# A change to a kernel

A Trainium2 kernel in raw Bass. Each change is traced through the code before it is run; then its result is given, and at the end why.

## The inputs

The reference program's inputs, by name, type and shape:

~~~text
L0_attn_a_x: float32 [16, 256, 128]
L0_attn_a_W_qkv: float32 [128, 6144]
L0_attn_a_W_out: float32 [1024, 128]
L0_attn_b_w_kv_down: float32 [128, 128]
L0_attn_b_w_kv_up: float32 [128, 2048]
L0_attn_b_w_q: float32 [128, 1024]
L0_attn_b_w_out: float32 [1024, 128]
L0_ffn_Wg: float32 [128, 8]
L0_ffn_bg: float32 [8]
L0_ffn_W1: float32 [8, 128, 256]
L0_ffn_b1: float32 [8, 256]
L0_ffn_W2: float32 [8, 256, 128]
L0_ffn_b2: float32 [8, 128]
L0_ffn_gamma: float32 [128]
L0_ffn_beta: float32 [128]
L1_attn_a_Wq: float32 [128, 128]
L1_attn_a_bq: float32 [128]
L1_attn_a_Wk: float32 [128, 128]
L1_attn_a_bk: float32 [128]
L1_attn_a_Wv: float32 [128, 128]
L1_attn_a_bv: float32 [128]
L1_attn_a_Wo: float32 [128, 128]
L1_attn_a_bo: float32 [128]
L1_attn_a_Whel: float32 [16, 64, 8]
L1_attn_a_bhel: float32 [16, 64]
L1_attn_b_Wv: float32 [128, 128]
L1_attn_b_Wo: float32 [128, 128]
L1_attn_b_Wg: float32 [16, 128]
L1_attn_b_Wb: float32 [16, 128]
L1_ffn_gate_w: float32 [8, 128]
L1_ffn_shared_gate: float32 [256, 128]
L1_ffn_shared_up: float32 [256, 128]
L1_ffn_shared_down: float32 [128, 256]
L1_ffn_r_gate: float32 [8, 256, 128]
L1_ffn_r_up: float32 [8, 256, 128]
L1_ffn_r_down: float32 [8, 128, 256]
~~~

## The kernel

This version passes the check below. Parts that the changes do not touch are left out, as marked.

~~~python
# ... lines 1 to 4 stand in the diff
BF16 = mybir.dt.bfloat16
I32 = mybir.dt.int32
ACT = mybir.ActivationFunctionType
ALU = mybir.AluOpType
AX = mybir.AxisListType
P = 128
BATCH = 16
SEQ = 256
TOK = BATCH * SEQ
TILES = TOK // P
HEADS = 16
PAIRS = HEADS // 2
STEPS = PAIRS * BATCH
TRI = 3 * P
EXPERTS = 8
CELLS = TILES * EXPERTS
U32 = mybir.dt.uint32
NEG = -3.0e38
def reached(eng, sem, count):
    if not isinstance(count, int) or count > 0:
        eng.wait_ge(sem, count)
# ... lines 26 to 50 left out
    def sb(self, name, shape, dt=F32):
        return self.ctx.enter_context(self.nc.sbuf_tensor(f"{self.name}_{name}", shape, dt))
    def bank(self, name, shape=(P, 512), dt=F32):
        return self.ctx.enter_context(self.nc.psum_tensor(f"{self.name}_{name}", list(shape), dt))
    def sem(self, name):
        s = self.nc.alloc_semaphore(f"{self.name}_{name}")
        self.sems.append(s)
        return s
# ... lines 59 to 67 left out
        def sb(name, shape, dt=F32):
            return ctx.enter_context(nc.sbuf_tensor(name, shape, dt))
        self.X = sb("X", [P, TILES, P])
        self.XN = sb("XN", [P, TILES, P])
        self.XNT = sb("XNT", [P, TOK])
        self.ident = sb("ident", [P, P])
        self.ident16 = sb("ident16", [P, P], BF16)
        self.future16 = sb("future16", [P, P], BF16)
class Routing:
    ROW = P + 1
    ROW2 = P + 2
    def __init__(self, nc, ctx):
        def sb(name, shape, dt=F32):
            return ctx.enter_context(nc.sbuf_tensor(name, shape, dt))
        self.tiles = TILES + EXPERTS - 1
        self.tiles2 = 2 * TILES + EXPERTS - 1
        self.ones = sb("rt_ones", [P, P])
        self.before = sb("rt_before", [P, P])
        self.same = sb("rt_same", [P, EXPERTS])
        self.earlier = sb("rt_earlier", [P, 2, CELLS])
# ... lines 88 to 90 left out
        self.token = sb("rt_token", [P, 2, TILES])
        self.slots = [nc.dram_tensor(f"rt_slots{i}", (self.tiles * P, self.ROW), F32).ap() for i in range(2)]
        self.slots2 = [nc.dram_tensor(f"rt_pairs{i}", (self.tiles2 * P, self.ROW2), F32).ap() for i in range(2)]
        self.back = nc.dram_tensor("rt_back", (2 * TOK + self.tiles2 * P, P), F32).ap()
def load_and_constants(nc, sh, rt, empty, x):
    with Phase(nc, "ld") as ph:
        loaded, zeroed, made = ph.sem("loaded"), ph.sem("zeroed"), ph.sem("made")
        filled, same_ok, spread, cut = (ph.sem(x) for x in ("filled", "same_ok", "spread", "cut"))
        with nc.Block() as block:
            @block.sync
            def _(sp):
                sp.dma_start(sh.X[:], x.rearrange("b (h p) c -> p (b h) c", p=P)).then_inc(loaded, 16)
                sp.wait_ge(loaded, 16)
            @block.gpsimd
            def _(pool):
                nc.gpsimd.memset(sh.ident[:], 0.0).then_inc(zeroed, 1)
# ... lines 107 to 116 left out
                nc.gpsimd.memset(rt.ones[:], 1.0).then_inc(filled, 1)
                nc.gpsimd.memset(rt.before[:], 1.0).then_inc(filled, 1)
# ... lines 119 to 140 left out
            def _(dve):
# ... lines 142 to 145 left out
                for c in range(2):
                    nc.vector.tensor_copy(rt.earlier[:, c, :].rearrange("p (t e) -> p t e", e=EXPERTS),
                                          rt.same[:].unsqueeze(1).broadcast_to([P, TILES, EXPERTS])).then_inc(spread, 1)
# ... lines 149 to 166 left out
def tile_statistics(nc, dve, st, src, stats):
    with dve.Fori(0, TILES // 8) as m:
        for i in range(8):
            t = 8 * m + i
            nc.vector.bn_stats(st[:, bass.ds(t, 1), :].rearrange("p a s -> p (a s)"),
                               src[:, bass.ds(t, 1), :].rearrange("p a c -> p (a c)")).then_inc(stats, 1)
    dve.wait_ge(stats, TILES)
def layernorm(nc, sh, name):
    G = TILES // 4
    with Phase(nc, name) as ph:
        st, mean, rstd, work = ph.sb("st", [P, TILES, 6]), ph.sb("mean", [P, TILES]), ph.sb("rstd", [P, TILES]), \
            ph.sb("work", [P, 7, TILES])
        turned = ph.bank("turned", (P, 4, 512))
        stats, chain, sqrt_in, sqrt_done = ph.sem("stats"), ph.sem("chain"), ph.sem("sqrt_in"), ph.sem("sqrt_done")
# ... lines 181 to 206 left out
def lookahead_attention(nc, sh, rt, empty, W_qkv, W_out):
    D = 64
    SCALE = D ** -0.5
    with Phase(nc, "aa") as ph:
# ... lines 211 to 229 left out
        look_mm, term_mm, score_mm, su_mm, turned, out_mm, y_mm = (
            ph.sem(x) for x in ("look_mm", "term_mm", "score_mm", "su_mm", "turned", "out_mm", "y_mm"))
        th_look_ok, th_su_ok, exp_ok, heads_ok = (ph.sem(x) for x in ("th_look_ok", "th_su_ok", "exp_ok", "heads_ok"))
        look_ok, term_ok, gated_ok, minus_ok, inv_ok, prob_ok, probT_ok, added = (
# ... lines 234 to 236 left out
        with nc.Block() as block:
# ... lines 238 to 430 left out
            def _(dve):
# ... lines 432 to 440 left out
                def gate(n, h):
# ... lines 442 to 496 left out
def latent_attention(nc, sh, hw, w_down, w_up, w_q, w_out):
    SCALE = 64 ** -0.5
    HD = HEADS * 64
    CHUNKS = TOK // 512
    with Phase(nc, "ab") as ph:
# ... lines 502 to 518 left out
        with nc.Block() as block:
            @block.sync
            def _(sp):
# ... lines 522 to 524 left out
                for p in turns(sp, PAIRS):
# ... lines 526 to 530 left out
                    sp.dma_start(wo[:], w_out[bass.ds(p * P, P), :]).then_inc(wo_in, 16)
                hw.load(sp, hel_zeroed, hel_loaded)
            @block.gpsimd
            def _(pool):
                def stage(n, k):
                    reached(pool, projected, 2 * (n - 1))
                    nc.gpsimd.tensor_copy(xs[:, k, :], latT[:, bass.ds((n % BATCH) * SEQ, SEQ)]).then_inc(staged, 1)
# ... lines 538 to 554 left out
                pool.wait_ge(lat_ok, CHUNKS)
                skewed(pool, STEPS, 2, body)
            @block.tensor
            def _(pe):
# ... lines 559 to 607 left out
                def output(n):
# ... lines 609 to 614 left out
                    ins.then_inc(y_mm, 1)
# ... lines 616 to 635 left out
                pe.wait_ge(lat_ok, CHUNKS)
                skewed(pe, STEPS, 3, body)
            @block.scalar
            def _(act):
                def keep(n, k, j):
                    act.wait_ge(projected, 2 * n + j + 1)
                    if j == 0:
                        reached(act, score_mm, 2 * n - 2)
                        nc.scalar.activation(qkv[:, k, 0:2, :].rearrange("p i s -> p (i s)"), proj[:, 0, :],
                                             ACT.Copy).then_inc(kept, 1)
                    else:
                        reached(act, out_mm, n - 1)
                        nc.scalar.activation(qkv[:, k, 2, :], proj[:, 1, 0:SEQ], ACT.Copy).then_inc(kept, 1)
                def exps(n, h):
                    act.wait_ge(low_ok, 2 * n + h + 1)
                    reached(act, turned, 2 * n + h - 1)
                    for t, (a, b) in enumerate(((0, P), (P, TRI))):
                        nc.scalar.activation(prob[:, h, a:b], ps_score[:, h, a:b], ACT.Exp, bias=low[:, h, t:t + 1],
                                             accum_out=total[:, h, t:t + 1]).then_inc(exp_ok, 1)
# ... lines 655 to 664 left out
                for c in range(CHUNKS):
                    act.wait_ge(lat_mm, c + 1)
                    nc.scalar.activation(latT[:, c * 512:(c + 1) * 512], proj[:, c % 2, :], ACT.Copy).then_inc(lat_ok, 1)
                skewed(act, STEPS, 1, body)
            @block.vector
            def _(dve):
# ... lines 671 to 676 left out
                def invert(n, h):
                    dve.wait_ge(exp_ok, 2 * (2 * n + h) + 2)
# ... lines 679 to 688 left out
                def add(n):
                    dve.wait_ge(y_mm, n + 1)
                    x = sh.X[:, bass.ds((n % BATCH) * 2, 2), :]
                    nc.vector.tensor_tensor(x, x, ps_out[:, 1, 0:SEQ].rearrange("p (t c) -> p t c", t=2),
                                            ALU.add).then_inc(added, 1)
# ... lines 694 to 697 left out
                    if o:
                        invert(n - 2, 1)
                    if a:
                        maximum(n - 1, 0)
                        maximum(n - 1, 1)
                    if o:
                        keep_turned(n - 2, 0)
                        keep_turned(n - 2, 1)
                    if a:
                        invert(n - 1, 0)
                    if y:
                        add(n - 3)
                skewed(dve, STEPS, 3, body)
# ... lines 711 to 722 stand in the diff
            "logit", "hit", "first", "second", "gate", "spot"))
        m1, m2, best, e = (ph.sb(x, [P, TILES]) for x in ("m1", "m2", "best", "e"))
        gateT = ph.sb("gateT", [E, TOK])
        amount = ph.sb("amount", [P, 2, P])
        padded = ph.sb("padded", [P, E], I32)
        prod = ph.sb("prod", [P, E, E])
        ends, base = ph.sb("ends", [P, E]), ph.sb("base", [P, E])
# ... lines 730 to 750 stand in the diff
        st, mean, rstd, work = ph.sb("st", [P, TILES, 6]), ph.sb("mean", [P, TILES]), ph.sb("rstd", [P, TILES]), \
# ... lines 752 to 757 stand in the diff
            @block.sync
            def _(sp):
# ... lines 760 to 798 stand in the diff
                    pool.wait_ge(home_ok, i + 1)
                    for j in range(lo, hi):
                        pool.wait_ge(y_ok, j + 1)
                        nc.gpsimd.indirect_dma_start(
# ... lines 803 to 812 stand in the diff
                for t in range(TILES):
# ... lines 814 to 849 stand in the diff
                        pe.wait_ge(arrived[part_of(j)], 16)
                    nc.tensor.transpose(ps_t[:, j % 2, 0:P], xin[:, j, 2:P + 2], sh.ident[:]).then_inc(x_mm, 1)
                def up(j):
                    owners[j] = nc.tensor.value_load(owner[0:1, j:j + 1], min_val=0, max_val=E - 1)
                    pe.wait_ge(x_ok, j + 1)
                    nc.tensor.matmul(ps_up[:, j % 2, 0:F], xT[:, j % 2, :],
                                     w1[:, bass.ds(owners[j], 1), :].rearrange("p a c -> p (a c)"),
                                     start=True, stop=True).then_inc(up_mm, 1)
                def turn_h(j):
                    pe.wait_ge(bias_ok, j + 1)
                    for i in range(2):
                        ins = nc.tensor.transpose(ps_h[:, j % 2, i * P:(i + 1) * P], hid[:, j % 2, i * P:(i + 1) * P],
                                                  sh.ident[:])
                    ins.then_inc(h_mm, 1)
                def lower(j):
                    pe.wait_ge(h_ok, j + 1)
                    reached(pe, y_ok, j - 1)
                    for i in range(2):
                        ins = nc.tensor.matmul(
                            ps_y[:, j % 2, 0:P], hidT[:, j % 2, i * P:(i + 1) * P],
# ... lines 870 to 878 stand in the diff
                    if 0 <= n - 3 < ROUTED:
                        turn_h(n - 3)
                    if 0 <= n - 4 < ROUTED:
                        lower(n - 4)
                    if 0 <= n - 1 < ROUTED:
                        up(n - 1)
# ... lines 885 to 903 stand in the diff
                    nc.scalar.activation(xT[:, j % 2, :], ps_t[:, j % 2, 0:P], ACT.Copy).then_inc(x_ok, 1)
                def relu(j):
                    act.wait_ge(h_mm, j + 1)
                    reached(act, y_mm, j - 1)
                    nc.scalar.activation(hidT[:, j % 2, :], ps_h[:, j % 2, 0:F], ACT.Relu).then_inc(h_ok, 1)
                for n in range(ROUTED + 3):
                    if n < ROUTED:
                        keep_x(n)
                    if 0 <= n - 3 < ROUTED:
                        relu(n - 3)
            @block.vector
            def _(dve):
                wide = [P, TILES, E]
                count = [0]
                def then(ins):
                    count[0] += 1
                    ins.then_inc(chain, 1)
                    dve.wait_ge(chain, count[0])
                def choose(onehot, top):
                    then(nc.vector.tensor_reduce(top[:], logit[:], AX.X, ALU.max))
                    then(nc.vector.tensor_tensor(hit[:], logit[:], top[:].unsqueeze(2).broadcast_to(wide), ALU.is_equal))
                    then(nc.vector.tensor_tensor(hit[:], hit[:], rt.prefer[:].unsqueeze(1).broadcast_to(wide), ALU.mult))
                    then(nc.vector.tensor_reduce(best[:], hit[:], AX.X, ALU.max))
                    then(nc.vector.tensor_tensor(onehot[:], hit[:], best[:].unsqueeze(2).broadcast_to(wide), ALU.is_equal))
                dve.wait_ge(wl, 48)
                dve.wait_ge(logit_mm, 1)
                then(nc.vector.tensor_tensor(logit[:], ps_t[:, 0, 0:CELLS].rearrange("p (t e) -> p t e", e=E),
                                             bgb[:].unsqueeze(1).broadcast_to(wide), ALU.add))
                choose(first, m1)
# ... lines 933 to 944 stand in the diff
                then(nc.vector.tensor_tensor(prod[:], padded[:].unsqueeze(1).broadcast_to([P, E, E]), rt.upto[:], ALU.mult))
                then(nc.vector.tensor_reduce(ends[:], prod[:], AX.X, ALU.add))
                then(nc.vector.tensor_tensor(base[:], ends[:], padded[:], ALU.subtract))
                then(nc.vector.tensor_tensor(spot[:], ps_t[:, 0, 0:CELLS].rearrange("p (t e) -> p t e", e=E),
                                             base[:].unsqueeze(1).broadcast_to(wide), ALU.add))
                then(nc.vector.tensor_tensor(logit[:], spot[:], first[:], ALU.mult))
                then(nc.vector.tensor_tensor(spot[:], spot[:], second[:], ALU.mult))
                then(nc.vector.tensor_reduce(place[:, 0, :], logit[:], AX.X, ALU.add))
                then(nc.vector.tensor_reduce(place[:, 1, :], spot[:], AX.X, ALU.add))
                nc.vector.tensor_copy(slot[:], place[:]).then_inc(slot_ok, 1)
                dve.wait_ge(weights_ok, 1)
                then(nc.vector.tensor_tensor(first[:], first[:], weight1.unsqueeze(2).broadcast_to(wide), ALU.mult))
# ... lines 957 to 971 stand in the diff
                    reached(dve, h_mm, j - 1)
                    nc.vector.tensor_tensor(hid[:, j % 2, :], ps_up[:, j % 2, 0:F],
                                            b1b[:, bass.ds(e_, 1), :].rearrange("p a c -> p (a c)"), ALU.add
                                            ).then_inc(bias_ok, 1)
                def keep_y(j):
                    dve.wait_ge(y_mm, j + 1)
# ... lines 978 to 996 stand in the diff
            def _(dve):
                dve.wait_ge(stats, TILES)
                row_statistics(nc, dve, st, mean, rstd, work, chain2, sqrt_in, sqrt_done)
                with dve.Fori(0, TILES // 8) as m:
                    for i in range(8):
                        t = 8 * m + i
                        a, x = (buf[:, bass.ds(t, 1), :].rearrange("p a c -> p (a c)") for buf in (acc, sh.X))
                        nc.vector.scalar_tensor_tensor(out=a, in0=a, scalar=mean[:, bass.ds(t, 1)], in1=gam[:],
                                                       op0=ALU.subtract, op1=ALU.mult).then_inc(centred, 1)
                    for i in range(8):
                        t = 8 * m + i
                        a, x = (buf[:, bass.ds(t, 1), :].rearrange("p a c -> p (a c)") for buf in (acc, sh.X))
# ... lines 1009 to 1015 left out
def routed_mixture(nc, sh, ew, rt, slots, name, gate_w):
    E, F = EXPERTS, 256
    CHUNKS = TOK // 512
    ROUTED = rt.tiles
    PARTS = ((0, 4), (4, 16), (16, ROUTED))
    with Phase(nc, name) as ph:
        wg = ph.sb("wg", [P, E])
        logit, hit, chosen, spot = (ph.sb(x, [P, TILES, E]) for x in ("logit", "hit", "chosen", "spot"))
        top, best, score, e = (ph.sb(x, [P, TILES]) for x in ("top", "best", "score", "e"))
        amount = ph.sb("amount", [P, 2, P])
# ... lines 1026 to 1029 left out
        slot = ph.sb("slot", [P, TILES], U32)
# ... lines 1031 to 1033 left out
        xr = ph.sb("xr", [P, TILES, rt.ROW])
        xin = ph.sb("xin", [P, ROUTED, rt.ROW])
# ... lines 1036 to 1038 left out
        ps_g, ps_u, ps_y, ps_t = (ph.bank(x, (P, 2, 512)) for x in ("ps_g", "ps_u", "ps_y", "ps_t"))
        (wl, logit_mm, chain, exp_in, exp_ok, chosen_ok, amount_mm, amount_ok, spot_mm, slot_ok, owner_ok, scaled,
         sent, up_mm, th_ok, gu_ok, hid_ok, down_mm, acc_ok) = (ph.sem(x) for x in (
             "wl", "logit_mm", "chain", "exp_in", "exp_ok", "chosen_ok", "amount_mm", "amount_ok", "spot_mm", "slot_ok",
             "owner_ok", "scaled", "sent", "up_mm", "th_ok", "gu_ok", "hid_ok", "down_mm", "acc_ok"))
        (home_ok, x_mm, x_ok, both_mm, rth_ok, rgu_ok, rhid_ok, h_mm, h_ok, y_mm, y_ok, summed) = (
            ph.sem(x) for x in ("home_ok", "x_mm", "x_ok", "both_mm", "rth_ok", "rgu_ok", "rhid_ok", "h_mm", "h_ok",
                                "y_mm", "y_ok", "summed"))
        returned = [ph.sem(f"returned{i}") for i in range(4)]
        marked = ph.sem("marked")
        arrived = [ph.sem(f"arrived{i}") for i in range(len(PARTS))]
        fetched = [ph.sem(f"fetched{i}") for i in range(4)]
        def part_of(j):
            return next(i for i, (lo, hi) in enumerate(PARTS) if lo <= j < hi)
        with nc.Block() as block:
            @block.sync
            def _(sp):
                with nc.allow_non_contiguous_dma("the router has a thousand weights"):
                    sp.dma_start(wg[:], gate_w.rearrange("e h -> h e")).then_inc(wl, 16)
                sp.wait_ge(sent, 16 * TILES)
                tiled = slots.rearrange("(j p) c -> p j c", p=P)
                for i, (lo, hi) in enumerate(PARTS):
                    sp.dma_start(xin[:, lo:hi, :], tiled[:, lo:hi, :]).then_inc(arrived[i], 16)
                for i in range(4):
                    sp.wait_ge(returned[i], 16 * len(range(i, ROUTED, 4)))
                back = rt.back[0:TOK, :].rearrange("(t p) c -> p t c", p=P)
                for i in range(4):
                    sp.dma_start(sh.XN[:, 8 * i:8 * i + 8, :], back[:, 8 * i:8 * i + 8, :]).then_inc(fetched[i], 16)
            @block.gpsimd
            def _(pool):
                nc.gpsimd.tensor_copy(xr[:, :, 0], rt.token[:, 0, :]).then_inc(marked, 1)
                pool.wait_ge(marked, 1)
                pool.wait_ge(slot_ok, 1)
                for t in range(TILES):
# ... lines 1073 to 1075 left out
                    ).then_inc(sent, 16)
                for i, (lo, hi) in enumerate(PARTS):
                    pool.wait_ge(arrived[i], 16)
                    nc.gpsimd.tensor_copy(home[:, lo:hi], xin[:, lo:hi, 0]).then_inc(home_ok, 1)
                    pool.wait_ge(home_ok, i + 1)
                    for j in range(lo, hi):
                        pool.wait_ge(y_ok, j + 1)
# ... lines 1083 to 1086 left out
            def _(pe):
                def up(c):
                    for j in range(2):
# ... lines 1090 to 1093 left out
                        ins.then_inc(up_mm, 1)
# ... lines 1095 to 1108 left out
                pe.wait_ge(chosen_ok, 1)
                cells = chosen[:].rearrange("p t e -> p (t e)")
# ... lines 1111 to 1113 left out
                ins.then_inc(amount_mm, 1)
                nc.tensor.matmul(ps_t[:, 0, 0:CELLS], rt.before[:], cells, start=True, stop=False)
                pe.wait_ge(amount_ok, 1)
# ... lines 1117 to 1121 left out
                ins.then_inc(spot_mm, 1)
# ... lines 1123 to 1127 left out
                def turn_x(j):
                    if j == PARTS[part_of(j)][0]:
                        pe.wait_ge(arrived[part_of(j)], 16)
                    nc.tensor.transpose(ps_t[:, j % 2, 0:P], xin[:, j, 1:P + 1], sh.ident[:]).then_inc(x_mm, 1)
                def both(j):
                    owners[j] = nc.tensor.value_load(owner[0:1, j:j + 1], min_val=0, max_val=E - 1)
                    pe.wait_ge(x_ok, j + 1)
# ... lines 1135 to 1140 left out
                def turn_h(j):
# ... lines 1142 to 1145 left out
                    ins.then_inc(h_mm, 1)
                def lower(j):
                    pe.wait_ge(h_ok, j + 1)
# ... lines 1149 to 1154 left out
                    ins.then_inc(y_mm, 1)
                pe.wait_ge(owner_ok, 1)
                pe.wait_ge(hid_ok, 2 * CHUNKS)
                pe.wait_ge(acc_ok, CHUNKS)
# ... lines 1159 to 1168 left out
            def _(act):
                act.wait_ge(exp_in, 1)
                nc.scalar.activation(e[:], top[:], ACT.Exp, scale=-1.0).then_inc(exp_ok, 1)
                act.wait_ge(amount_mm, 1)
                nc.scalar.activation(amount[:].rearrange("p a c -> p (a c)"), ps_t[:, 1, 0:2 * P],
                                     ACT.Copy).then_inc(amount_ok, 1)
                for c in range(CHUNKS):
                    for j in range(2):
                        act.wait_ge(up_mm, 2 * c + j + 1)
# ... lines 1178 to 1204 left out
            def _(dve):
                wide = [P, TILES, E]
                count = [0]
                def then(ins):
                    count[0] += 1
                    ins.then_inc(chain, 1)
                    dve.wait_ge(chain, count[0])
# ... lines 1212 to 1287 left out
        def sb(name):
            return ctx.enter_context(nc.sbuf_tensor(name, [P, 18, P], F32))
        self.gate, self.up, self.down = sb("gateT"), sb("upT"), sb("downT")
def load_experts(nc, sh, ew, shared_gate, shared_up, shared_down, r_gate, r_up, r_down):
    with Phase(nc, "ew") as ph:
# ... lines 1293 to 1295 left out
        loaded = [ph.sem(f"loaded{m}") for m in range(3)]
# ... lines 1297 to 1325 left out
        def sb(name, shape):
            return ctx.enter_context(nc.sbuf_tensor(f"hw_{name}", shape, F32))
# ... lines 1328 to 1331 left out
        self.bias = sb("bias", [P, PAIRS, 2])
# ... lines 1333 to 1362 left out
def helical_attention(nc, sh, hw):
    HD, HX = 8, 64
    TURNS = STEPS // 2
    UNITS = 4
# ... lines 1367 to 1370 left out
    with Phase(nc, "la") as ph:
        woT = ph.sb("woT", [P, P])
        bias, bob, bvb = hw.bias, hw.bob, hw.bvb
# ... lines 1374 to 1451 left out
        with Phase(nc, "lm") as ps:
            KINDS = 4
            GROUP = 4
# ... lines 1455 to 1490 left out
            GROUPS = BATCH // GROUP
            LANDED = 16 * 3 * MOVES // 2
            with nc.Block() as block:
# ... lines 1494 to 1524 left out
                def _(pool):
                    def values(o, k):
# ... lines 1527 to 1625 left out
                def _(act):
# ... lines 1627 to 1635 left out
                    def exps(a, u):
                        act.wait_ge(low_ok, UNITS * a + u + 1)
                        reached(act, turned, UNITS * (a - 1) + u + 1)
                        for c in range(2):
                            nc.scalar.activation(prob[:, u, c, :], ps_score[:, u, c * SEQ:(c + 1) * SEQ], ACT.Exp,
                                                 bias=low[:, u, c:c + 1]).then_inc(exp_ok, 1)
# ... lines 1642 to 1717 left out
        with Phase(nc, "lo") as ps:
# ... lines 1719 to 1721 left out
            log_ok, inv_ok, normed, y_mm, shifted, added, moved, moved_too = (ps.sem(x) for x in (
# ... lines 1723 to 1771 left out
def token_projection(nc, sh, name, src, w, bias):
    CH = TOK // 512
    with Phase(nc, name) as ps:
        bank, ps_y = ps.bank("bank", (P, 2, 512)), ps.bank("ps_y", (P, 2, 512))
        srcT = ps.sb("srcT", [P, 2, 512])
        turned, kept, y_mm, biased, added = (ps.sem(x) for x in ("turned", "kept", "y_mm", "biased", "added"))
# ... lines 1778 to 1810 left out
def delta_attention(nc, sh, Wv, Wo, Wg, Wb):
# ... lines 1812 to 1815 left out
    BLOCKS = SEQ // STEP
    QUARTERS = 4
    RUN = BLOCKS // QUARTERS
    CHUNK = 8
    CHUNKS = BLOCKS // CHUNK
    WIDE = BATCH * HD
    CH = TOK // 512
    with Phase(nc, "da") as ph:
        betaT, vT = (ph.sb(x, [P, TOK + SLOT]) for x in ("betaT", "vT"))
        gateT = ph.sb("gateT", [P, TOK])
# ... lines 1826 to 1935 left out
        with Phase(nc, "dr") as ps:
            by_block = [t.rearrange("p (b n i) -> p b n i", b=BATCH, i=STEP) for t in (
                rT[:], betaT[:, 1:TOK + 1], vT[:, 1:TOK + 1], sh.XN[:].rearrange("p t c -> p (t c)"))]
            keys, writes, v_next, values = by_block
# ... lines 1940 to 1959 left out
            FIRST = (0, 3, 5)
            def later(q, j):
                lo = FIRST[j]
# ... lines 1963 to 2100 left out
        with Phase(nc, "do") as ps:
            bank = ps.bank("bank", (P, 2, 512))
            y_mm, added = (ps.sem(x) for x in ("y_mm", "added"))
# ... lines 2104 to 2132 left out
        sh = Shared(nc, ctx)
        rt = Routing(nc, ctx)
# ... lines 2135 to 2173 left out
~~~

## The check

Each version is built for the chip and then run in the instruction-level simulator with its race detector on. The run must end, and the outputs must be finite and agree with the reference within bounds. A version can fail by a data race, a semaphore race, a deadlock, NaN or inf, wrong values, a read of memory that it has not written, or a refusal by the build. The simulator fills memory that was never written with NaN and refuses most reads of bytes that still belong to an earlier tile.

## Change 1, to the kernel above

~~~diff
--- before.py
+++ after.py
@@ -1,4 +1,5 @@
 from contextlib import ExitStack
+import itertools
 import concourse.bass as bass
 from concourse import mybir
 F32 = mybir.dt.float32
@@ -711,12 +712,23 @@
 def top2_mixture(nc, sh, rt, slots, name, Wg, bg, W1, b1, W2, b2, gamma, beta):
     E, F = EXPERTS, 256
     CHUNKS = TOK // 512
-    ROUTED = rt.tiles2
+    DENSE = 12
+    SENT = TILES - DENSE
+    UNITS = DENSE // 4 * E
+    RING = 8
+    GROUPS = DENSE // 4
+    BIASED = [(c, 0) for c in range(GROUPS, CHUNKS)] + [(c, E * c + 9) for c in range(GROUPS)]
+    WHEN = list(itertools.accumulate((least for c, least in BIASED), lambda a, least: max(a + 1, least), initial=10))[1:]
+    ROUTED = 2 * SENT + E - 1
     PARTS = ((0, 4), (4, 20), (20, ROUTED))
     with Phase(nc, name) as ph:
         wg = ph.sb("wg", [P, E])
         bgb = ph.sb("bgb", [P, E])
         w1, b1b = ph.sb("w1", [P, E, F]), ph.sb("b1b", [P, E, F])
+        b1T = ph.sb("b1T", [P, E, 2])
+        hT = ph.sb("hT", [P, 2, 2, 512])
+        ring = ph.sb("ring", [P, RING, 4, P])
+        weight = ph.sb("weight", [P, 2, TILES])
         w2, b2s = ph.sb("w2", [P, E, 2, P]), ph.sb("b2s", [E, P])
         gam, bet = ph.sb("gam", [P, P]), ph.sb("bet", [P, P])
         logit, hit, first, second, gate, spot = (ph.sb(x, [P, TILES, E]) for x in (
@@ -730,21 +742,22 @@
         place, slot = ph.sb("place", [P, 2, TILES]), ph.sb("slot", [P, 2, TILES], U32)
         past, passed = ph.sb("past", [1, ROUTED, E]), ph.sb("passed", [1, ROUTED])
         owner = ph.sb("owner", [1, ROUTED], I32)
-        xr = ph.sb("xr", [P, 2, TILES, rt.ROW2])
+        xr = ph.sb("xr", [P, 2, SENT, rt.ROW2])
         xin = ph.sb("xin", [P, ROUTED, rt.ROW2])
         home = ph.sb("home", [P, ROUTED], U32)
         xT, hid, hidT, yout = ph.sb("xT", [P, 2, P]), ph.sb("hid", [P, 2, F]), ph.sb("hidT", [P, 2, F]), \
             ph.sb("yout", [P, 4, P])
-        weight1, weight2 = xr[:, 0, :, 1], xr[:, 1, :, 1]
+        weight1, weight2 = weight[:, 0, :], weight[:, 1, :]
         acc = sh.XN
-        both = xin[:].rearrange("p j c -> p (j c)")[:, 0:2 * TOK].rearrange("p (k t c) -> p k t c", k=2, c=P)
+        both = xin[:].rearrange("p j c -> p (j c)")[:, 0:2 * SENT * P].rearrange("p (k t c) -> p k t c", k=2, c=P)
         ps_t, ps_up, ps_h, ps_y = (ph.bank(x, (P, 2, 512)) for x in ("ps_t", "ps_up", "ps_h", "ps_y"))
         (loaded, wl, logit_mm, chain, exp_in, exp_ok, gate_ok, gateT_mm, gateT_ok, b2_mm, b2_ok, copied, marked, chosen_ok,
          amount_mm, amount_ok, spot_mm, weights_ok, slot_ok, owner_ok, sent, home_ok, x_mm, x_ok, up_mm, bias_ok, h_mm,
-         h_ok, y_mm, y_ok, paired, added) = (ph.sem(x) for x in (
+         h_ok, y_mm, y_ok, paired, added, w1_in, w2_in, dense_h, dense_relu, dense_y, dense_kept, summed_up) = (ph.sem(x) for x in (
              "loaded", "wl", "logit_mm", "chain", "exp_in", "exp_ok", "gate_ok", "gateT_mm", "gateT_ok", "b2_mm", "b2_ok",
              "copied", "marked", "chosen_ok", "amount_mm", "amount_ok", "spot_mm", "weights_ok", "slot_ok", "owner_ok",
-             "sent", "home_ok", "x_mm", "x_ok", "up_mm", "bias_ok", "h_mm", "h_ok", "y_mm", "y_ok", "paired", "added"))
+             "sent", "home_ok", "x_mm", "x_ok", "up_mm", "bias_ok", "h_mm", "h_ok", "y_mm", "y_ok", "paired", "added", "w1_in",
+             "w2_in", "dense_h", "dense_relu", "dense_y", "dense_kept", "summed_up"))
         arrived = [ph.sem(f"arrived{i}") for i in range(len(PARTS))]
         returned = [ph.sem(f"returned{i}") for i in range(4)]
         fetched = [ph.sem(f"fetched{i}") for i in range(4)]
@@ -752,6 +765,7 @@
             ph.sb("work", [P, 7, TILES])
         stats, chain2, sqrt_in, sqrt_done, centred, shifted, summed = (ph.sem(x) for x in (
             "stats", "chain2", "sqrt_in", "sqrt_done", "centred", "shifted", "summed"))
+        FETCHES = [(DENSE + SENT * i // 4, DENSE + SENT * (i + 1) // 4) for i in range(4)]
         def part_of(j):
             return next(i for i, (lo, hi) in enumerate(PARTS) if lo <= j < hi)
         with nc.Block() as block:
@@ -760,39 +774,40 @@
                 sp.dma_start(wg[:], Wg).then_inc(wl, 16)
                 sp.dma_start(bgb[:], bg.partition_broadcast(P)).then_inc(wl, 16)
                 sp.dma_start(b2s[:], b2).then_inc(wl, 16)
-                sp.dma_start(w1[:], W1.rearrange("e d f -> d e f")).then_inc(loaded, 16)
-                sp.dma_start(w2[:], W2.rearrange("e (j f) d -> f e j d", j=2)).then_inc(loaded, 16)
+                sp.dma_start(w1[:], W1.rearrange("e d f -> d e f")).then_inc(w1_in, 16)
+                with nc.allow_non_contiguous_dma("the biases are two thousand values"):
+                    sp.dma_start(b1T[:], b1.rearrange("e (j f) -> f e j", j=2)).then_inc(w1_in, 16)
+                sp.dma_start(w2[:], W2.rearrange("e (j f) d -> f e j d", j=2)).then_inc(w2_in, 16)
                 sp.dma_start(b1b[:].rearrange("p e f -> p (e f)"), b1.rearrange("e f -> (e f)").partition_broadcast(P)
                              ).then_inc(loaded, 16)
                 sp.dma_start(gam[:], gamma.partition_broadcast(P)).then_inc(loaded, 16)
                 sp.dma_start(bet[:], beta.partition_broadcast(P)).then_inc(loaded, 16)
-                sp.wait_ge(sent, 32 * TILES)
+                sp.wait_ge(sent, 32 * SENT)
                 tiled = slots.rearrange("(j p) c -> p j c", p=P)
                 for i, (lo, hi) in enumerate(PARTS):
                     sp.dma_start(xin[:, lo:hi, :], tiled[:, lo:hi, :]).then_inc(arrived[i], 16)
                 for i in range(4):
                     sp.wait_ge(returned[i], 16 * len(range(i, ROUTED, 4)))
                 back = rt.back[0:2 * TOK, :].rearrange("(k t p) c -> p k t c", p=P, k=2)
-                for i in range(4):
+                for i, (lo, hi) in enumerate(FETCHES):
                     for k in range(2):
-                        sp.dma_start(both[:, k, 8 * i:8 * i + 8, :], back[:, k, 8 * i:8 * i + 8, :]
-                                     ).then_inc(fetched[i], 16)
+                        sp.dma_start(both[:, k, lo - DENSE:hi - DENSE, :], back[:, k, lo:hi, :]).then_inc(fetched[i], 16)
             @block.gpsimd
             def _(pool):
-                nc.gpsimd.tensor_copy(xr[:, :, :, 0], rt.token[:]).then_inc(marked, 1)
+                nc.gpsimd.tensor_copy(xr[:, :, :, 0], rt.token[:, :, DENSE:TILES]).then_inc(marked, 1)
                 pool.wait_ge(marked, 1)
+                pool.wait_ge(loaded, 48)
+                for c in range(CHUNKS):
+                    x = sh.X[:, 4 * c:4 * c + 4, :]
+                    nc.gpsimd.tensor_tensor(x, x, bet[:].unsqueeze(1).broadcast_to([P, 4, P]), ALU.add).then_inc(shifted, 1)
                 pool.wait_ge(weights_ok, 1)
                 pool.wait_ge(slot_ok, 1)
                 for k in range(2):
-                    for t in range(TILES):
-                        pool.wait_ge(copied, CHUNKS * k + t // 4 + 1)
+                    for t in range(SENT):
+                        pool.wait_ge(copied, SENT // 4 * k + t // 4 + 1)
                         nc.gpsimd.indirect_dma_start(
-                            slots, bass.IndirectOffsetOnAxis(ap=slot[:, k, t:t + 1], axis=0), xr[:, k, t, :], None
-                        ).then_inc(sent, 16)
-                pool.wait_ge(loaded, 80)
-                for c in range(CHUNKS):
-                    x = sh.X[:, 4 * c:4 * c + 4, :]
-                    nc.gpsimd.tensor_tensor(x, x, bet[:].unsqueeze(1).broadcast_to([P, 4, P]), ALU.add).then_inc(shifted, 1)
+                            slots, bass.IndirectOffsetOnAxis(ap=slot[:, k, DENSE + t:DENSE + t + 1], axis=0),
+                            xr[:, k, t, :], None).then_inc(sent, 16)
                 for i, (lo, hi) in enumerate(PARTS):
                     pool.wait_ge(arrived[i], 16)
                     nc.gpsimd.tensor_copy(home[:, lo:hi], xin[:, lo:hi, 0]).then_inc(home_ok, 1)
@@ -803,10 +818,10 @@
                             rt.back, bass.IndirectOffsetOnAxis(ap=home[:, j:j + 1], axis=0), yout[:, j % 4, :], None
                         ).then_inc(returned[j % 4], 16)
                 pool.wait_ge(shifted, CHUNKS)
-                for i in range(4):
+                for i, (lo, hi) in enumerate(FETCHES):
                     pool.wait_ge(fetched[i], 32)
-                    a = both[:, 0, 8 * i:8 * i + 8, :]
-                    nc.gpsimd.tensor_tensor(a, a, both[:, 1, 8 * i:8 * i + 8, :], ALU.add).then_inc(paired, 1)
+                    a = both[:, 0, lo - DENSE:hi - DENSE, :]
+                    nc.gpsimd.tensor_tensor(a, a, both[:, 1, lo - DENSE:hi - DENSE, :], ALU.add).then_inc(paired, 1)
             @block.tensor
             def _(pe):
                 pe.wait_ge(wl, 48)
@@ -814,36 +829,70 @@
                     ins = nc.tensor.matmul(ps_t[:, 0, t * E:(t + 1) * E], sh.XNT[:, t * P:(t + 1) * P], wg[:],
                                            start=True, stop=True)
                 ins.then_inc(logit_mm, 1)
-                pe.wait_ge(chosen_ok, 1)
                 cells = hit[:].rearrange("p t e -> p (t e)")
-                for c in range(2):
-                    ins = nc.tensor.matmul(ps_t[:, 1, c * P:(c + 1) * P], cells[:, c * P:(c + 1) * P], rt.ones[:],
-                                           start=True, stop=True)
-                ins.then_inc(amount_mm, 1)
-                nc.tensor.matmul(ps_t[:, 0, 0:CELLS], rt.before[:], cells, start=True, stop=False)
-                pe.wait_ge(amount_ok, 1)
-                for c in range(2):
-                    nc.tensor.matmul(ps_t[:, 0, 0:CELLS], amount[:, c, :], rt.earlier[:, c, :], start=False, stop=c == 1)
-                for c in range(2):
-                    ins = nc.tensor.matmul(ps_t[:, 1, 256:256 + E], amount[:, c, :], rt.same[:], start=c == 0,
-                                           stop=c == 1)
-                ins.then_inc(spot_mm, 1)
-                pe.wait_ge(slot_ok, 1)
-                pe.wait_ge(gate_ok, 1)
-                for c in range(CHUNKS + 1):
-                    if c < CHUNKS:
-                        reached(pe, gateT_ok, c)
-                        for i in range(4):
-                            ins = nc.tensor.transpose(ps_t[0:E, 0, i * P:(i + 1) * P], gate[:, 4 * c + i, :], sh.ident[:])
-                        ins.then_inc(gateT_mm, 1)
-                    if c > 0:
-                        pe.wait_ge(gateT_ok, c)
-                        reached(pe, b2_ok, c - 1)
-                        for i in range(4):
-                            t = 4 * (c - 1) + i
-                            ins = nc.tensor.matmul(ps_t[:, 1, i * P:(i + 1) * P], gateT[:, t * P:(t + 1) * P], b2s[:],
-                                                   start=True, stop=True)
-                        ins.then_inc(b2_mm, 1)
+                def amounts():
+                    pe.wait_ge(chosen_ok, 1)
+                    for c in range(2):
+                        ins = nc.tensor.matmul(ps_t[:, 1, c * P:(c + 1) * P], cells[:, c * P:(c + 1) * P], rt.ones[:],
+                                               start=True, stop=True)
+                    ins.then_inc(amount_mm, 1)
+                    nc.tensor.matmul(ps_t[:, 0, 0:CELLS], rt.before[:], cells, start=True, stop=False)
+                def spots():
+                    pe.wait_ge(amount_ok, 1)
+                    for c in range(2):
+                        nc.tensor.matmul(ps_t[:, 0, 0:CELLS], amount[:, c, :], rt.earlier[:, c, :], start=False, stop=c == 1)
+                    for c in range(2):
+                        ins = nc.tensor.matmul(ps_t[:, 1, 256:256 + E], amount[:, c, :], rt.same[:], start=c == 0,
+                                               stop=c == 1)
+                    ins.then_inc(spot_mm, 1)
+                def turn_gates(n):
+                    if n == 0:
+                        pe.wait_ge(slot_ok, 1)
+                        pe.wait_ge(gate_ok, 1)
+                    reached(pe, gateT_ok, n)
+                    for i in range(4):
+                        ins = nc.tensor.transpose(ps_t[0:E, 0, i * P:(i + 1) * P], gate[:, 4 * BIASED[n][0] + i, :],
+                                                  sh.ident[:])
+                    ins.then_inc(gateT_mm, 1)
+                def last_bias(n):
+                    pe.wait_ge(gateT_ok, n + 1)
+                    reached(pe, b2_ok, n)
+                    for i in range(4):
+                        t = 4 * BIASED[n][0] + i
+                        ins = nc.tensor.matmul(ps_t[:, 1, i * P:(i + 1) * P], gateT[:, t * P:(t + 1) * P], b2s[:],
+                                               start=True, stop=True)
+                    ins.then_inc(b2_mm, 1)
+                def dense_up(u):
+                    g, ex = u // E, u % E
+                    reached(pe, dense_relu, 2 * (u - 1))
+                    for i, ps in enumerate((ps_up, ps_h)):
+                        nc.tensor.matmul(ps[:, u % 2, :], w1[:, ex, i * P:(i + 1) * P], sh.XNT[:, g * 512:(g + 1) * 512],
+                                         start=True, stop=True).then_inc(dense_h, 1)
+                def dense_lower(u):
+                    ex = u % E
+                    pe.wait_ge(dense_relu, 2 * u + 2)
+                    reached(pe, dense_kept, u - 1)
+                    for i in range(4):
+                        for q in range(2):
+                            ins = nc.tensor.matmul(ps_y[:, u % 2, i * P:(i + 1) * P], hT[:, u % 2, q, i * P:(i + 1) * P],
+                                                   w2[:, ex, q, :], start=q == 0, stop=q == 1)
+                    ins.then_inc(dense_y, 1)
+                pe.wait_ge(w1_in, 32)
+                for u in range(max(UNITS, WHEN[-1]) + 1):
+                    if u < UNITS:
+                        dense_up(u)
+                    if u == 1:
+                        pe.wait_ge(w2_in, 16)
+                    if 0 < u <= UNITS:
+                        dense_lower(u - 1)
+                    if u == 3:
+                        amounts()
+                    if u == 4:
+                        spots()
+                    if u + 1 in WHEN:
+                        turn_gates(WHEN.index(u + 1))
+                    if u in WHEN:
+                        last_bias(WHEN.index(u))
                 owners = {}
                 def turn_x(j):
                     if j == PARTS[part_of(j)][0]:
@@ -870,9 +919,9 @@
                             w2[:, bass.ds(owners[j], 1), i, :].rearrange("p a c -> p (a c)"),
                             start=i == 0, stop=i == 1)
                     ins.then_inc(y_mm, 1)
-                pe.wait_ge(loaded, 80)
                 pe.wait_ge(owner_ok, 1)
                 pe.wait_ge(b2_ok, CHUNKS)
+                pe.wait_ge(dense_kept, UNITS)
                 for n in range(ROUTED + 4):
                     if n < ROUTED:
                         turn_x(n)
@@ -885,19 +934,40 @@
             @block.scalar
             def _(act):
                 def copy_rows(k):
-                    for c in range(CHUNKS):
-                        nc.scalar.activation(xr[:, k, 4 * c:4 * c + 4, 2:P + 2], sh.XN[:, 4 * c:4 * c + 4, :], ACT.Copy
+                    for c in range(SENT // 4):
+                        t = DENSE + 4 * c
+                        nc.scalar.activation(xr[:, k, 4 * c:4 * c + 4, 2:P + 2], sh.XN[:, t:t + 4, :], ACT.Copy
                                              ).then_inc(copied, 1)
+                def dense_hidden(u):
+                    for i, ps in enumerate((ps_up, ps_h)):
+                        act.wait_ge(dense_h, 2 * u + i + 1)
+                        reached(act, dense_y, u - 1)
+                        nc.scalar.activation(hT[:, u % 2, i, :], ps[:, u % 2, :], ACT.Relu, bias=b1T[:, u % E, i:i + 1]
+                                             ).then_inc(dense_relu, 1)
+                def dense_keep(u):
+                    act.wait_ge(dense_y, u + 1)
+                    reached(act, summed_up, 4 * (u - RING + 1))
+                    nc.scalar.activation(ring[:, u % RING].rearrange("p t c -> p (t c)"), ps_y[:, u % 2, :], ACT.Copy
+                                         ).then_inc(dense_kept, 1)
                 copy_rows(0)
-                act.wait_ge(exp_in, 1)
-                nc.scalar.activation(e[:], m2[:], ACT.Exp).then_inc(exp_ok, 1)
-                act.wait_ge(amount_mm, 1)
-                nc.scalar.activation(amount[:].rearrange("p a c -> p (a c)"), ps_t[:, 1, 0:2 * P],
-                                     ACT.Copy).then_inc(amount_ok, 1)
                 copy_rows(1)
-                for c in range(CHUNKS):
-                    act.wait_ge(gateT_mm, c + 1)
-                    nc.scalar.activation(gateT[:, c * 512:(c + 1) * 512], ps_t[0:E, 0, :], ACT.Copy).then_inc(gateT_ok, 1)
+                act.wait_ge(w1_in, 32)
+                for u in range(max(UNITS, WHEN[-1]) + 1):
+                    if u == 3:
+                        act.wait_ge(exp_in, 1)
+                        nc.scalar.activation(e[:], m2[:], ACT.Exp).then_inc(exp_ok, 1)
+                    if u < UNITS:
+                        dense_hidden(u)
+                    if 0 < u <= UNITS:
+                        dense_keep(u - 1)
+                    if u == 3:
+                        act.wait_ge(amount_mm, 1)
+                        nc.scalar.activation(amount[:].rearrange("p a c -> p (a c)"), ps_t[:, 1, 0:2 * P],
+                                             ACT.Copy).then_inc(amount_ok, 1)
+                    if u + 1 in WHEN:
+                        c = BIASED[WHEN.index(u + 1)][0]
+                        act.wait_ge(gateT_mm, WHEN.index(u + 1) + 1)
+                        nc.scalar.activation(gateT[:, c * 512:(c + 1) * 512], ps_t[0:E, 0, :], ACT.Copy).then_inc(gateT_ok, 1)
                 def keep_x(j):
                     act.wait_ge(x_mm, j + 1)
                     reached(act, up_mm, j - 1)
@@ -933,12 +1003,14 @@
                 then(nc.vector.scalar_tensor_tensor(out=logit[:], in0=first[:], scalar=NEG, in1=logit[:], op0=ALU.mult,
                                                     op1=ALU.add))
                 choose(second, m2)
-                nc.vector.tensor_tensor(hit[:], first[:], second[:], ALU.add).then_inc(chosen_ok, 1)
+                then(nc.vector.tensor_tensor(hit[:], first[:], second[:], ALU.add))
+                nc.vector.memset(hit[:, 0:DENSE, :], 0.0).then_inc(chosen_ok, 1)
                 nc.vector.tensor_tensor(m2[:], m2[:], m1[:], ALU.subtract).then_inc(exp_in, 1)
                 dve.wait_ge(exp_ok, 1)
                 then(nc.vector.tensor_scalar(m1[:], e[:], 1.0, None, ALU.add))
                 then(nc.vector.reciprocal(weight1, m1[:]))
-                nc.vector.tensor_tensor(weight2, e[:], weight1, ALU.mult).then_inc(weights_ok, 1)
+                then(nc.vector.tensor_tensor(weight2, e[:], weight1, ALU.mult))
+                nc.vector.tensor_copy(xr[:, :, :, 1], weight[:, :, DENSE:TILES]).then_inc(weights_ok, 1)
                 dve.wait_ge(spot_mm, 1)
                 then(nc.vector.tensor_scalar(padded[:], ps_t[:, 1, 256:256 + E], float(P - 1), None, ALU.add))
                 then(nc.vector.tensor_scalar(padded[:], padded[:], -P, None, ALU.bitwise_and))
@@ -957,15 +1029,36 @@
                 then(nc.vector.tensor_tensor(second[:], second[:], weight2.unsqueeze(2).broadcast_to(wide), ALU.mult))
                 nc.vector.tensor_tensor(gate[:], first[:], second[:], ALU.add).then_inc(gate_ok, 1)
                 then(nc.vector.tensor_tensor(past[:], ends[0:1, :].unsqueeze(1).broadcast_to([1, ROUTED, E]),
-                                             rt.start[0:1, :].unsqueeze(2).broadcast_to([1, ROUTED, E]), ALU.is_le))
+                                             rt.start[0:1, 0:ROUTED].unsqueeze(2).broadcast_to([1, ROUTED, E]), ALU.is_le))
                 then(nc.vector.tensor_reduce(passed[:], past[:], AX.X, ALU.add))
                 nc.vector.tensor_scalar(owner[:], passed[:], float(E - 1), None, ALU.min).then_inc(owner_ok, 1)
                 dve.wait_ge(owner_ok, 1)
-                dve.wait_ge(copied, 2 * CHUNKS)
-                for c in range(CHUNKS):
-                    dve.wait_ge(b2_mm, c + 1)
+                dve.wait_ge(gate_ok, 1)
+                dve.wait_ge(copied, 2 * (SENT // 4))
+                def combine(u):
+                    g, ex = u // E, u % E
+                    dve.wait_ge(dense_kept, u + 1)
+                    for i in range(4):
+                        t = 4 * g + i
+                        reached(dve, summed_up, 4 * (u - 1) + i + 1 if ex else 0)
+                        nc.vector.scalar_tensor_tensor(out=acc[:, t, :], in0=ring[:, u % RING, i, :],
+                                                       scalar=gate[:, t, ex:ex + 1], in1=acc[:, t, :], op0=ALU.mult,
+                                                       op1=ALU.add).then_inc(summed_up, 1)
+                def add_last_bias(n):
+                    c = BIASED[n][0]
+                    dve.wait_ge(b2_mm, n + 1)
                     nc.vector.tensor_tensor(acc[:, 4 * c:4 * c + 4, :], acc[:, 4 * c:4 * c + 4, :],
                                             ps_t[:, 1, :].rearrange("p (t c) -> p t c", t=4), ALU.add).then_inc(b2_ok, 1)
+                for u in range(max(UNITS, WHEN[-1] - 1)):
+                    if u < UNITS:
+                        combine(u)
+                    if u == UNITS - 1:
+                        dve.wait_ge(summed_up, 4 * UNITS)
+                    if u + 2 in WHEN:
+                        add_last_bias(WHEN.index(u + 2))
+                dve.wait_ge(b2_ok, CHUNKS)
+                for t in range(DENSE):
+                    nc.vector.bn_stats(st[:, t, :], acc[:, t, :]).then_inc(stats, 1)
                 def bias(j):
                     e_ = nc.vector.value_load(owner[0:1, j:j + 1], min_val=0, max_val=E - 1)
                     dve.wait_ge(up_mm, j + 1)
@@ -978,19 +1071,18 @@
                     reached(dve, returned[j % 4], 16 * (j // 4))
                     nc.vector.tensor_scalar(yout[:, j % 4, :], ps_y[:, j % 2, 0:P], xin[:, j, 1:2], None, ALU.mult
                                             ).then_inc(y_ok, 1)
-                dve.wait_ge(loaded, 80)
+                dve.wait_ge(loaded, 48)
                 for n in range(ROUTED + 4):
                     if 0 <= n - 4 < ROUTED:
                         keep_y(n - 4)
                     if 0 <= n - 1 < ROUTED:
                         bias(n - 1)
-                dve.wait_ge(b2_ok, CHUNKS)
-                for i in range(4):
+                for i, (lo, hi) in enumerate(FETCHES):
                     dve.wait_ge(paired, i + 1)
-                    a = acc[:, 8 * i:8 * i + 8, :]
-                    nc.vector.tensor_tensor(a, a, both[:, 0, 8 * i:8 * i + 8, :], ALU.add).then_inc(added, 1)
+                    a = acc[:, lo:hi, :]
+                    nc.vector.tensor_tensor(a, a, both[:, 0, lo - DENSE:hi - DENSE, :], ALU.add).then_inc(added, 1)
                     dve.wait_ge(added, i + 1)
-                    for t in range(8 * i, 8 * i + 8):
+                    for t in range(lo, hi):
                         nc.vector.bn_stats(st[:, t, :], acc[:, t, :]).then_inc(stats, 1)
         with nc.Block() as block:
             @block.vector
~~~

### Trace

1. Hunks in diff order.
- Header: `itertools` import.
- Constants: DENSE=12, SENT=20, UNITS=24, RING=8, GROUPS=3, BIASED, WHEN, ROUTED=47. New tiles are b1T, hT, ring and weight.
- xr shrinks to 20 tiles, `both` to 2*SENT*P, and weight1/weight2 move to `weight`. Seven new semaphores; FETCHES.
- sync: w1 and b1T go on w1_in, w2 on w2_in; loaded totals 48, sent 32*20.
- gpsimd: the bet add on sh.X moves earlier; scatter and pairing cover tiles 12..31.
- tensor: dense_up/dense_lower on ps_up, ps_h, ps_y; gate transposes and bias matmuls on ps_t are spread by WHEN.
- scalar: copy_rows is shortened; dense_hidden, dense_keep, and gateT copies by WHEN.
- vector: hit memset, weight copy, combine, add_last_bias, early bn_stats, five-tile final adds.

2. Schedule. BIASED = (3,0),(4,0),(5,0),(6,0),(7,0),(0,9),(1,17),(2,25). Accumulating from 10 with max(a+1, least) gives WHEN = [11,12,13,14,15,16,17,25]. PE and ACT run u=0..25, so `turn_gates` falls at u=10..16 and 24, and `last_bias` at 11..17 and 25. DVE runs `range(max(24, 24))`, u=0..23, with `add_last_bias` at u=9..15 and 23. All eight chunks occur on each engine.

3. Space. Added: hT 8192, ring 16384, b1T 64, weight 256, total 24896 bytes. Removed: xr 33280-20800=12480 and xin (71-47)*520=12480, total 24960, plus smaller `past` and `home`. The net is a decrease. `both` needs 5120 elements of 47*130=6110, so it fits.

4. Loads. The only waits on w1_in are for 32, both DMAs together; w2_in waits 16; `loaded` receives b1b, gam and bet, 48. PE waits w1_in before `dense_up` and w2_in at u=1 before `dense_lower(0)`. ACT waits w1_in before reading b1T. The source of b1T is non-contiguous, and it stands under `allow_non_contiguous_dma`. No partial count is relied on.

5. Can the early part deadlock? PE u=3 issues up(3) after relu 4, lower(2) after relu 6, then amounts after chosen_ok, which DVE gives without needing the dense loop. ACT u=3 waits exp_in (DVE, early), then hidden(3), keep(2), then amount_mm. PE u=4: lower(3) needs relu 8, issued by ACT before the amount copy, then spots needs amount_ok. ACT keep(8), at u=9, waits summed_up 4, from combine(0), which needs gate_ok, which needs spot_mm from PE u=4. No cycle.

6. Middle and last trips. DVE u=9 waits b2_mm 1, from PE u=11. That needs relu 22 and gateT_ok 1 (ACT u=10, after keep(9), which needs summed_up 8). DVE has issued combine(9) by then. At DVE u=23, b2_mm 8 comes from PE u=25; ACT u=24 performs keep(23), needing summed_up 64, already issued. It progresses.

7. PSUM reuse. `dense_up(u)` overwrites bank u%2 after `dense_relu` 2*(u-1), so hidden(u-2) has read it. `dense_lower(u)` waits `dense_kept` u-1, so keep(u-2) is done. hT is overwritten after dense_y u-1. The ps_t bank 0 transposes wait gateT_ok n and bank 1 matmuls wait b2_ok n; the first transpose also waits slot_ok, after DVE's spot reads. The routed loop starts after b2_ok 8 and dense_kept 24. Distinct users of each bank are ordered.

8. Ring reuse. keep(u) waits summed_up 4*(u-7). For u=8 that is 4, all of combine(0); for u=23 it is 64, all of combine(15). Closed.

9. Chosen, weights and rows. `then(... hit ...)` completes before the memset of hit[:,0:12], whose chosen_ok gates PE. weight2 is completed by `then` before the xr column 1 copy, whose weights_ok gates the scatter. Column 0 is covered by marked, columns 2.. by copied. The routed cells number 20 tiles, at most 47 slot tiles with padding, equal to ROUTED.

10. Accumulation on acc. combine(u) reads and writes acc[:, t, :] with
`reached(dve, summed_up, 4 * (u - 1) + i + 1 if ex else 0)`.
For u=1, i=0 this is 1, exactly the preceding write of tile 0. At ex=0 a new set of tiles begins, last written by an earlier block, and the sparse copies read only tiles 12..31. Within the group each read-after-write has its wait.

11. Is the bias add equally ordered after the last combine of its chunk? It has only `dve.wait_ge(b2_mm, n + 1)`.
- n=0..4 (chunks 3..7, tiles 12..31): combine never touches them, and `copied` 10 was waited.
- n=5 (chunk 0, u=14): combine(14), i=3 waited 4*13+4=56, above the 32 that closes group 0. Closed.
- n=7 (chunk 2, u=23): `if u == UNITS - 1: dve.wait_ge(summed_up, 4 * UNITS)` precedes it, 96. Closed.
- n=6 (chunk 1): WHEN[6]=17, so u=15. combine(15) has g=1, ex=7 and writes acc tiles 4..7, raising summed_up to 61..64. The greatest summed_up value waited there is 4*14+3+1=60, which covers combine(14). `add_last_bias(6)` follows at once and reads and writes acc[:, 4:8, :], the four tiles just being written. The guard at u==23 does not apply.

12. Does b2_mm 7 carry the order indirectly? `last_bias(6)` is at PE u=17: it needs gateT_ok 7, b2_ok 6, dense_relu 34 and dense_kept 15. b2_ok 6 comes from DVE u=14, before combine(15). gateT_ok 7 is ACT u=16, after keep(15), which waited summed_up 32. hidden(16) waits dense_y 15. keep(14) waited 28. None depends on summed_up 61..64, so the chain does not order combine(15) before the bias add.

13. Does the vector queue itself order them? The Trainium skill's VectorE page says the drain does not make a same-engine read-after-write safe, and reports the tail of a tile written by the preceding op read stale without a semaphore. Tile 7 is written by the instruction directly in front. A wait on PE's semaphore is no completion wait for combine(15). The code otherwise treats such pairs this way: `then`, and `dve.wait_ge(added, i + 1)` before bn_stats.

14. Remaining places. The early bn_stats follow b2_ok 8 and summed_up 96. FETCHES are (12,17),(17,22),(22,27),(27,32); stats total 12+20=32=TILES. Each fetched[i] receives two DMAs and is waited at 32. The moved bet add touches sh.X only, and `shifted` reaches 8. No further fault.

15. The forecast is an unordered read-after-write and write-after-write on acc[:, 4:8, :] between combine(15) and add_last_bias(6), on every schedule, since no wait reaches 64 between them. The race detector should report it when DVE reaches u=15. Values may well be right in order, but the ordering is missing.

Verdict before the run: it fails with a data race (chance of passing: 9 in 100).

### Result

The version failed with a data race.

~~~text
RaceCondition: Single-core race (core 0)
READ(XN) without proper synchronization with prior op WRITE(XN) which is DVE instruction #2810, but this READ is only synchronized with DVE instructions through #2809.
Prior Instruction I-4965 : DVE TensorScalarPtr wait:S[fa_summed_up]>=57 out=[dt.float32@XN_set+512:[[4096, 128], [1, 128]]] in=[dt.float32@fa_ring_set+3584:[[4096, 128], [1, 128]], dt.float32@fa_gate_set+39:[[256, 128], [1, 1]], dt.float32@XN_set+512:[[4096, 128], [1, 128]]] op0=AluOpType.mult reverse0=False op1=AluOpType.add reverse1=False apply_transpose=False is_tensor_scalar_addr=False is_scalar_tensor_tensor=True is_tensor_tensor_scan=False negate_second_output=False  update:S[fa_summed_up]++1
Current Instruction I-4973 : DVE TensorTensor wait:S[fa_b2_mm]>=7 out=[dt.float32@XN_set+512:[[4096, 128], [1, 512]]] in=[dt.float32@XN_set+512:[[4096, 128], [1, 512]], dt.float32@fa_ps_t_set+512:[[1024, 128], [1, 512]]] op=AluOpType.add  update:S[fa_b2_ok]++1
~~~

## Trying a fix

Step 11 found this fault: prior I-4965, with its wait for 57, is combine(15) at i=0 on tile 4, and current I-4973, with `fa_b2_mm` at 7, is add_last_bias(6). A repair can wait for 64 there; `4 * E * (c + 1)` serves every dense chunk.

~~~diff
--- before.py
+++ after.py
@@ -1048,4 +1048,5 @@
                     c = BIASED[n][0]
                     dve.wait_ge(b2_mm, n + 1)
+                    reached(dve, summed_up, 4 * E * (c + 1) if c < GROUPS else 0)
                     nc.vector.tensor_tensor(acc[:, 4 * c:4 * c + 4, :], acc[:, 4 * c:4 * c + 4, :],
                                             ps_t[:, 1, :].rearrange("p (t c) -> p t c", t=4), ALU.add).then_inc(b2_ok, 1)
~~~

The new wait asks for 32, 64 and 96 for chunks 0, 1 and 2, so every combine write to a chunk has landed before its bias add. At u=14, 15 and 23 those increments are all issued earlier on the same queue, so no deadlock arises; chunks 3 to 7 get no wait. No space changes. The remaining risk is a later fault in the routed part or the final sums, which the stopped run did not reach. Chance of passing: 88 in 100.

The patched version passed the check.

The run confirms the cause: with the wait the whole check passes; the patched version was not run on a chip. The patch cures the fault, since the wait for 64 orders the combine's writes before the bias add. The wait for 32 follows one for 56, and the one for 96 repeats the guard at u=23. It gives up only the unsafe overlap at u=15; the printed code shows no other place to mend.

## Why change 1 failed

The rule, from the message, is that a read needs proper synchronization with the prior write, such as a wait that covers it, even on one engine. Before the change the bias adds were safe: no `combine` wrote `acc` in this block, and each add had its own tiles. On a chip actual harm is unclear: of the skill's measured cases the tail is nearest, but tile 7 is read last and the PE wait may add delay.

The trace in hindsight. The forecast before the first run was right. Step 11 decided it, 60 waited against 64 needed, and step 12 closed the indirect route through `b2_mm`; the message agrees with both.

One side remark is false as a count of rows. Step 9 says "The routed cells number 20 tiles", but each token of the 20 tiles has two choices. That makes 40 tiles of rows, plus at most 7 of padding, 47 = ROUTED; its conclusion stands.

Step 13 takes tile 7 for its tail-of-tile case, while the message names tile 4, the first unsynchronised write. The patched version keeps the guard at u=23, which its own wait for chunk 2 now makes redundant.

To carry over. When other accesses to an accumulator are interleaved by a schedule with a semaphore-counted chain of updates on the same engine, compute for each access the highest count already waited, directly or through another engine's waits, and compare it with the count of the last update to those tiles.
